# A change to a kernel

A Trainium2 kernel in raw Bass. Each change is traced through the code before it is run; then its result is given, and at the end why.

## The kernel

This version passes the check below. Parts that the changes do not touch are left out, as marked.

~~~python
import concourse.bass as bass
from concourse import mybir
from concourse.alu_op_type import AluOpType as ALU
from contextlib import ExitStack
def flamingo(nc, x, ctx_kv, g_xattn, g_ffn, Wq, bq, Wk, bk, Wv, bv, Wo, bo, w_router, w1, w2, w3, out):
    f32, f32r, i32, bf16 = mybir.dt.float32, mybir.dt.float32r, mybir.dt.int32, mybir.dt.bfloat16
    ACT, AX = mybir.ActivationFunctionType, mybir.AxisListType
    B, SQ, EMB = x.shape
    SK = ctx_kv.shape[2]
    HEADS, HD = 16, EMB // 16
    KC = 3
    KW = SK // KC
    P = 128
    DC = EMB // P
    PAIRS = HEADS // 2
    SKP = SK + 1
    QW = 2 * SQ
    KQ = SKP + QW
    LN_EPS = 1e-5
    ONE_ROW = 96
    NSLOT = 3
    NX = 16
    GB = 4
    NG = B // GB
    NE, _, F = w1.shape
    TOK = B * SQ
    TOP = 2
    FC = (F + P - 1) // P
    TILES = TOP * TOK // P + NE - 1
    PER_E = TOK // P
    ROWS = (NE * PER_E + NE) * P
    EARLY, SNAP = 28, 4
    TW = 64
    NS = 3
    NXG, NY = 6, 4
    NI = 8
    xn_dram = nc.dram_tensor("xn_scratch", (TOK + P, EMB), f32, kind="Internal").ap()
    table = nc.dram_tensor("slot_table", (ROWS, 2), i32, kind="Internal").ap()
    ctx = ExitStack()
    late = ExitStack()
    with ctx, late:
        def sb(name, shape, dt=f32):
            return ctx.enter_context(nc.sbuf_tensor(name, shape, dt))
        def sem(name):
            return ctx.enter_context(nc.semaphore(name))
        ident = sb("ident", [P, P])
        head_rows, q_mask = sb("head_rows", [P, 8]), sb("q_mask", [P, 2])
        wq_sb, wk_sb, wv_sb, wo_sb = (sb(n, [P, DC, EMB]) for n in ("wq_sb", "wk_sb", "wv_sb", "wo_sb"))
        bq_sb, bk_sb = sb("bq_sb", [P, DC]), sb("bk_sb", [P, DC])
        bv_col, bo_sb = sb("bv_col", [P, DC]), sb("bo_sb", [SQ, EMB])
        gates_in, tanh_g = sb("gates_in", [SQ, 2]), sb("tanh_g", [SQ, 2])
        bo_gated = sb("bo_gated", [SQ, EMB])
        wr_sb, wr_t = sb("wr_sb", [NE, EMB]), sb("wr_t", [P, DC, NE])
        xa = sb("xa", [SQ, NX, EMB])
        st1, mv1, rstd1 = sb("st1", [SQ, GB, 6]), sb("mv1", [SQ, 2, GB, 2]), sb("rstd1", [SQ, 2, GB])
        half1, lnv1, lnr1, lnt1 = (sb(n, [SQ, GB]) for n in ("half1", "lnv1", "lnr1", "lnt1"))
        st2, mv2, rstd2 = sb("st2", [SQ, 6]), sb("mv2", [SQ, 2, 2]), sb("rstd2", [SQ, 2])
        half2, lnv2, lnr2, lnt2 = (sb(n, [SQ, 1]) for n in ("half2", "lnv2", "lnr2", "lnt2"))
        ctx_t = sb("ctx_t", [P, NSLOT, DC, SK])
        xn, xn_t = sb("xn", [SQ, EMB]), sb("xn_t", [P, DC, SQ])
        q_raw, q_msk = sb("q_raw", [P, DC, SQ]), sb("q_msk", [P, DC, 2, SQ])
        KLO, QHI, KHI, QLO = 0, SKP, KQ, KQ + SKP
        v_sb = sb("v_sb", [KW, NSLOT, KC, HEADS, 32])
        negmax = sb("negmax", [SQ, 2, 2, 4])
        negmax_t = sb("negmax_t", [8, 2, SQ], f32r)
        probs = sb("probs", [KW, 2, KC, 4 * SQ])
        pv_t = sb("pv_t", [P, 4, SQ])
        rsum, o_nat, o_t = sb("rsum", [SQ, HEADS]), sb("o_nat", [SQ, EMB]), sb("o_t", [P, DC, SQ])
        xn2, xn2_t = sb("xn2", [SQ, GB, EMB]), sb("xn2_t", [P, GB, DC, SQ])
        lg = sb("lg", [SQ, 2, GB, NE])
        r_max, r_max2, r_col, r_inv = (sb(n, [SQ, GB]) for n in ("r_max", "r_max2", "r_col", "r_inv"))
        r_eq, r_lg2, r_slot = (sb(n, [SQ, GB, NE]) for n in ("r_eq", "r_lg2", "r_slot"))
        r_exp = sb("r_exp", [SQ, GB * NE + GB])
        r_mask, r_pick = sb("r_mask", [SQ, TOP, GB, NE]), sb("r_pick", [SQ, TOP, GB, NE])
        both = sb("both", [SQ, GB, NE], bf16)
        r_new = sb("r_new", [SQ, NE])
        cum = sb("cum", [SQ, 2, NE], bf16)
        slots = sb("slots", [SQ, TOP * GB])
        slots_i = sb("slots_i", [SQ, 2, TOP * GB], i32)
        pay = sb("pay", [SQ, B, TOP, 2], i32)
        first_e = sb("first_e", [SQ, NE])
        e_cap = sb("e_cap", [SQ, NE])
        before, ones = sb("before", [SQ, SQ], bf16), sb("ones", [SQ, SQ], bf16)
        iota_i, iota_c = sb("iota_i", [P, P], i32), sb("iota_c", [P, P])
        pad_tab = sb("pad_tab", [ROWS // 256, 2, P, 2], i32)
        thresh, floors = sb("thresh", [1, PER_E]), sb("floors", [1, PER_E])
        taken, taken_c = sb("taken", [1, NE + 1]), sb("taken_c", [1, NE])
        n_cmp = sb("n_cmp", [1, NE, PER_E])
        n_tiles, n_rest, ct_a, ct_b, n_gap = (sb(n, [1, NE]) for n in ("n_tiles", "n_rest", "ct_a", "ct_b", "n_gap"))
        e_cmp, e_mul, e_mul2 = (sb(n, [1, TW, NE]) for n in ("e_cmp", "e_mul", "e_mul2"))
        e_tile, s_tile, w_tile, w_pad = (sb(n, [1, TW]) for n in ("e_tile", "s_tile", "w_tile", "w_pad"))
        e_idx, s_idx, w_idx = (sb(n, [1, TW], i32) for n in ("e_idx", "s_idx", "w_idx"))
        idx = sb("idx", [P, NI, 2], i32)
        w1_sb, w3_lo = sb("w1_sb", [P, DC, NE, F]), sb("w3_lo", [P, NE, F])
        split = late.enter_context(nc.sbuf_tensor("split", [P, 2, DC, 2 * KQ], f32r))
        stack = late.enter_context(nc.sbuf_tensor("stack", [ONE_ROW + 1, NSLOT, PAIRS, KQ], f32r))
        late.close()
        w2_sb, w3_hi = sb("w2_sb", [P, FC, NE, EMB]), sb("w3_hi", [P, NE, F])
        xg, xg_t = sb("xg", [P, NXG, EMB]), sb("xg_t", [P, NS, DC, P])
        silu, h, h_t = sb("silu", [P, F]), sb("h", [P, FC * P]), sb("h_t", [P, FC, P])
        y = sb("y", [P, NY, EMB])
        ps = ctx.enter_context(nc.psum_tensor("ps", [P, 8, 512], f32))
        WARM = 56
        MAXB, EXPB, PVB, BA, BB_, BC = 0, 2, 4, 5, 6, 7
        XTB, AB, BB, HTB, YB = 0, 1, 2, 3, 4
        s_ident, s_heads, s_rows = sem("s_ident"), sem("s_heads"), sem("s_rows")
        s_wk, s_wq, s_wv, s_wo, s_bo, s_gate, s_wr = (sem(n) for n in ("s_wk", "s_wq", "s_wv", "s_wo", "s_bo", "s_gate", "s_wr"))
        s_x = [sem(f"s_xload{n}") for n in range(4)]
        s_ctx = [sem(f"s_ctx{n}") for n in range(NSLOT)]
        s_stack = [sem(f"s_stack{n}") for n in range(NSLOT)]
        s_nmrow = [[sem(f"s_nmrow{h}{n}") for n in range(NSLOT)] for h in range(2)]
        s_msk, s_tanh, s_bog, s_link = sem("s_msk"), sem("s_tanh"), sem("s_bog"), sem("s_link")
        s_half1, s_ln1, s_rs1, s_rstd1 = (sem(n) for n in ("s_half1", "s_ln1", "s_rs1", "s_rstd1"))
        s_half2, s_ln2, s_rs2, s_rstd2 = (sem(n) for n in ("s_half2", "s_ln2", "s_rs2", "s_rstd2"))
        s_bv, s_bvb, s_bo_ps = sem("s_bv"), sem("s_bvb"), sem("s_bo_ps")
        s_split0, s_one, s_vpad = sem("s_split0"), sem("s_one"), sem("s_vpad")
        s_met_sp, s_met_gp = sem("s_met_sp"), sem("s_met_gp")
        s_xn, s_xn_ps, s_xn_t, s_xb = sem("s_xn"), sem("s_xn_ps"), sem("s_xn_t"), sem("s_xb")
        s_k_ps, s_khi, s_klo = sem("s_k_ps"), sem("s_khi"), sem("s_klo")
        s_q_ps, s_q_raw, s_qhi, s_qlo = (sem(n) for n in ("s_q_ps", "s_q_raw", "s_qhi", "s_qlo"))
        s_v_ps, s_v = sem("s_v_ps"), sem("s_v")
        s_max_ps, s_max, s_nm_ps, s_nm_t = (sem(n) for n in ("s_max_ps", "s_max", "s_nm_ps", "s_nm_t"))
        s_exp_ps, s_exp, s_pv, s_pv_t = (sem(n) for n in ("s_exp_ps", "s_exp", "s_pv", "s_pv_t"))
        s_ot_ps, s_rsum, s_o_nat, s_on_ps, s_o_t = (sem(n) for n in ("s_ot_ps", "s_rsum", "s_o_nat", "s_on_ps", "s_o_t"))
        s_o_ps, s_x2, s_st2 = sem("s_o_ps"), sem("s_x2"), sem("s_st2")
        s_x2st = [sem(f"s_x2st{n}") for n in range(GB)]
        s_xn2_end = sem("s_xn2_end")
        s_xn2, s_xn2_ps, s_xn2_t, s_lg_ps, s_lg = (sem(n) for n in ("s_xn2", "s_xn2_ps", "s_xn2_t", "s_lg_ps", "s_lg"))
        s_xn2st = [sem(f"s_xn2st{n}") for n in range(GB)]
        s_wr_ps, s_wr_t = sem("s_wr_ps"), sem("s_wr_t")
        s_shift, s_rexp, s_both, s_cum, s_rank = (sem(n) for n in ("s_shift", "s_rexp", "s_both", "s_cum", "s_rank"))
        s_slot, s_slots = sem("s_slot"), sem("s_slots")
        s_pay0, s_pad, s_iota, s_shape = sem("s_pay0"), sem("s_pad"), sem("s_iota"), sem("s_shape")
        s_tab0, s_spare = sem("s_tab0"), sem("s_spare")
        s_scat = [sem(f"s_scat{n}") for n in range(2)]
        s_tot, s_map = sem("s_tot"), sem("s_map")
        s_w13, s_w2 = sem("s_w13"), sem("s_w2")
        s_idx_in = [sem(f"s_idx_in{n}") for n in range(NI)]
        s_xg = [sem(f"s_xg{n}") for n in range(NXG)]
        s_add, s_done = [sem(f"s_add{n}") for n in range(NI)], sem("s_done")
        s_xg_ps, s_xg_t, s_hpad = sem("s_xg_ps"), sem("s_xg_t"), sem("s_hpad")
        s_a, s_b, s_silu, s_h, s_h_ps, s_h_t, s_y_ps, s_y = (sem(f"f_{n}") for n in ("a", "b", "silu", "h", "h_ps", "h_t", "y_ps", "y"))
        FIRST, LAST = -3, B
        SPARE = 32 * DC + 16 * (B - GB * (SNAP + 1))
        LG, RK, CT = 384, 400, 440
        UNITS = [list(range(n, n + GB)) for n in range(0, B, GB)]
        NU = len(UNITS)
        def routed_in(i):
            if i == B - 1:
                return NU - 2
            return (i - 6) // GB if i >= 6 and (i - 6) % GB == 0 and (i - 6) // GB < NU - 2 else None
        def settled_in(i):
            return (i - 7) // GB if i >= 7 and (i - 7) % GB == 0 and (i - 7) // GB < NU - 2 else None
        def placed_before(u):
            return TOP * sum(len(UNITS[n]) for n in range(u % 2, u, 2))
        def placed(n, g):
            return 16 * TOP * sum(len(UNITS[u]) for u in range(g, n, 2))
        def wait(eng, s, v):
            if v > 0:
                eng.wait_ge(s, v)
        def place_of(n):
            return (n - B) % NSLOT
        def max_banks(c, t):
            return (BB_, BC) if c == B - 1 and t in (3, 5) else (MAXB, MAXB + 1)
        def live(n):
            return n if 0 <= n < B else None
        def xrow(n):
            return xa[:, n % NX, :]
        def bc_e(ap):
            return ap.rearrange("p (b o) -> p b o", o=1).broadcast_to([SQ, GB, NE])
        def bc_b(ap):
            return ap.rearrange("p (o e) -> p o e", o=1).broadcast_to([SQ, GB, NE])
        block = ctx.enter_context(nc.Block())
        @block.sync
        def _(sp):
            def load_ctx(b):
                wait(sp, s_v_ps, KC * (b - NSLOT + 1))
                sp.dma_start(ctx_t[:, b % NSLOT, :, :], ctx_kv[b, :, :].rearrange("(c p) s -> p c s", p=P)).then_inc(s_ctx[b % NSLOT], 16)
            def load_x(g):
                if g >= 4:
                    wait(sp, s_xn2, GB * (g - 3))
                    for n in range(GB):
                        wait(sp, s_x2st[n], 16 * (g - 3))
                sp.dma_start(xa[:, GB * g % NX:GB * g % NX + GB, :], x[GB * g:GB * g + GB, :, :].rearrange("b q d -> q b d")).then_inc(s_x[g % 4], 16)
            load_x(0)
            sp.dma_start(wq_sb[:, :, :], Wq.rearrange("(k p) n -> p k n", p=P)).then_inc(s_wq, 16)
            load_ctx(0)
            sp.dma_start(wk_sb[:, :, :], Wk.rearrange("(k p) n -> p k n", p=P)).then_inc(s_wk, 16)
            sp.dma_start(bq_sb[:, :], bq.rearrange("(k p) -> p k", p=P), allow_slow_non_contiguous=True).then_inc(s_wq, 16)
            sp.dma_start(bk_sb[:, :], bk.rearrange("(k p) -> p k", p=P), allow_slow_non_contiguous=True).then_inc(s_wk, 16)
            sp.dma_start(wv_sb[:, :, :], Wv.rearrange("(k p) n -> p k n", p=P)).then_inc(s_wv, 16)
            load_ctx(1)
            load_ctx(2)
            def store_x2(b):
                wait(sp, s_st2, b + 1)
                sp.dma_start(out[SQ * b:SQ * b + SQ, :], xrow(b)).then_inc(s_x2st[b % GB], 16)
            def store_xn2(r):
                if r == GB * (SNAP + 1):
                    sp.wait_ge(s_spare, SPARE)
                sp.wait_ge(s_xn2 if r < B - 1 else s_xn2_end, min(r + 1, B - 1) if r < B - 1 else 1)
                sp.dma_start(xn_dram[SQ * r:SQ * r + SQ, :], xn2[:, r % GB, :]).then_inc(s_xn2st[r % GB], 16)
            def load_idx(t):
                at = sp.value_load(s_idx[0:1, t:t + 1], min_val=0, max_val=ROWS // P - 1)
                if t >= NI:
                    sp.wait_ge(s_y, t - NI + 1)
                sp.dma_start(idx[:, t % NI, :], table.rearrange("(t p) c -> t p c", p=P)[bass.ds(at, 1), :, :].rearrange("t p c -> p (t c)")
                             ).then_inc(s_idx_in[t % NI], 16)
            def load_w2(c):
                n = min(P, F - P * c)
                sp.dma_start(w2_sb[0:n, c, :, :], w2[:, P * c:P * c + n, :].rearrange("e p d -> p e d")).then_inc(s_w2, 16)
            for i in range(FIRST, LAST + 1):
# ... lines 212 to 272 left out
            for t in range(TILES):
                sp.wait_ge(s_add[t % NI], 16 * (t // NI + 1))
                sp.sem_inc(s_done, 1)
                if t + NI == EARLY:
                    sp.wait_ge(s_map, 2)
                    for g in range(2):
# ... lines 279 to 283 left out
        def _(gp):
# ... lines 285 to 306 left out
            def nm_rows(c, half):
                wait(gp, s_nm_t, 2 * c + half + 1)
                wait(gp, s_exp_ps, 12 * (c - NSLOT + 1))
                gp.sem_inc(s_met_gp, 1)
                dst = stack[ONE_ROW:ONE_ROW + 1, place_of(c), 4 * half:4 * half + 4, :].bitcast(f32)
                for h in range(2):
                    gp.dma_start(dst[:, :, SKP + SQ * h:SKP + SQ * h + SQ],
                                 negmax_t[4 * h:4 * h + 4, half, :].bitcast(f32)).then_inc(s_nmrow[half][c % NSLOT], 16)
            def place(u, j, k):
                gp.wait_ge(s_slots, u + 1)
                gp.sem_inc(s_met_gp, 1)
                gp.indirect_dma_start(table, bass.IndirectOffsetOnAxis(ap=slots_i[:, u % 2, GB * k + j:GB * k + j + 1], axis=0),
                                      pay[:, UNITS[u][j], k, :], None).then_inc(s_scat[u % 2], 16)
            def step(i):
# ... lines 321 to 325 left out
                if r is not None:
# ... lines 327 to 329 left out
                    wait(gp, s_xn2st[r % GB], 16 * (r // GB))
                    gp.tensor_scalar(xn2[:, r % GB, :], xrow(r), mv2[:, r % 2, 0:1], rstd2[:, r % 2:r % 2 + 1], ALU.subtract, ALU.mult).then_inc(s_xn2, 1)
                if i == B - 1:
                    gp.wait_ge(s_exp_ps, 12 * (B - 1))
# ... lines 334 to 349 left out
                if a is not None:
# ... lines 351 to 355 left out
                    for h in range(2):
                        mask = q_mask[:, h:h + 1].broadcast_to([P, DC * SQ]).rearrange("p (k q) -> p k q", k=DC)
                        gp.tensor_tensor(q_msk[:, :, h, :], q_raw[:, :, :], mask, ALU.mult)
                        last = gp.tensor_tensor(split[:, a % 2, :, QHI + SQ * h:QHI + SQ * h + SQ], q_raw[:, :, :], mask, ALU.mult)
                    last.then_inc(s_qhi, 1)
                    gp.wait_ge(s_qhi, a + 1)
                    gp.tensor_tensor(split[:, a % 2, :, QLO:QLO + QW], q_msk[:, :, :, :].rearrange("p k h q -> p k (h q)"),
                                     split[:, a % 2, :, QHI:QHI + QW].bitcast(f32), ALU.subtract).then_inc(s_qlo, 1)
                if u is not None:
                    gp.wait_ge(s_pv, 4 * b + 3)
# ... lines 366 to 379 left out
            def stored(n_batches):
                for n in range(GB):
                    gp.wait_ge(s_xn2st[n], 16 * (n_batches // GB))
                    gp.wait_ge(s_x2st[n], 16 * (n_batches // GB))
                gp.sem_inc(s_met_gp, 1)
            def gather(t):
                gp.wait_ge(s_idx_in[t % NI], 16 * (t // NI + 1))
                wait(gp, s_xg_ps, t - NXG + 1)
                gp.sem_inc(s_met_gp, 1)
                gp.indirect_dma_start(xg[:, t % NXG, :], None, xn_dram, bass.IndirectOffsetOnAxis(ap=idx[:, t % NI, 0:1], axis=0)
                                      ).then_inc(s_xg[t % NXG], 16)
            def add(t):
                if t > 0:
                    done = gp.value_load(w_idx[0:1, t:t + 1], min_val=1, max_val=TILES)
                    gp.wait_ge(s_done, done)
                gp.wait_ge(s_y, t + 1)
                gp.sem_inc(s_met_gp, 1)
                gp.indirect_dma_start(out, bass.IndirectOffsetOnAxis(ap=idx[:, t % NI, 0:1], axis=0), y[:, t % NY, :], None,
                                      compute_op=ALU.add).then_inc(s_add[t % NI], 16)
            AHEAD = 4
# ... lines 400 to 402 left out
            for t in range(0, TILES + 1):
                if t + AHEAD == EARLY:
                    gp.wait_ge(s_spare, SPARE)
                    stored(B)
# ... lines 407 to 413 left out
        def _(act):
            def load_x(g):
                act.dma_start(xa[:, GB * g:GB * g + GB, :], x[GB * g:GB * g + GB, :, :].rearrange("b q d -> q b d")).then_inc(s_x[g], 16)
            def load_out_weights(g):
                for m in range(2):
                    act.dma_start(wo_sb[64 * g + 32 * m:64 * g + 32 * m + 32, :, :],
                                  Wo.rearrange("(m k g r) n -> m g r k n", m=2, k=2, g=2)[m, g, :, :, :]).then_inc(s_wo, 16)
                    act.dma_start(bv_col[64 * g + 32 * m:64 * g + 32 * m + 32, :],
                                  bv.rearrange("(m k g r) -> m g r k", m=2, k=2, g=2)[m, g, :, :], allow_slow_non_contiguous=True).then_inc(s_bv, 16)
            act.dma_start(gates_in[:, 0:1], g_xattn.rearrange("(a b) -> a b", a=1).broadcast_to([SQ, 1])).then_inc(s_gate, 16)
            act.dma_start(gates_in[:, 1:2], g_ffn.rearrange("(a b) -> a b", a=1).broadcast_to([SQ, 1])).then_inc(s_gate, 16)
            act.wait_ge(s_gate, 32)
            act.activation(tanh_g[:, :], gates_in[:, :], ACT.Tanh).then_inc(s_tanh, 1)
            act.preload_act_table_set("natural_log_exp_and_others")
            def root1(g):
                act.wait_ge(s_half1, g + 1)
                act.activation(lnv1[:, :], half1[:, :], ACT.Ln, scale=-2.0).then_inc(s_ln1, 1)
                act.wait_ge(s_ln1, g + 1)
                act.activation(lnr1[:, :], lnv1[:, :], ACT.Exp, scale=-0.5).then_inc(s_rs1, 1)
            def turned(t):
                act.wait_ge(s_xg_ps, t + 1)
                wait(act, s_b, t - NS + 1)
                act.activation(xg_t[:, t % NS, :, :], ps[:, XTB, 0:DC * P], ACT.Copy).then_inc(s_xg_t, 1)
            def root2(r):
                act.wait_ge(s_half2, r + 1)
                act.activation(lnv2[:, :], half2[:, :], ACT.Ln, scale=-2.0).then_inc(s_ln2, 1)
                act.wait_ge(s_ln2, r + 1)
                act.activation(lnr2[:, :], lnv2[:, :], ACT.Exp, scale=-0.5).then_inc(s_rs2, 1)
            def route_exp(u):
                act.wait_ge(s_shift, u + 1)
                act.activation(r_exp[:, :], r_exp[:, :], ACT.Exp).then_inc(s_rexp, 1)
            def value_out(s, ch, bank):
                act.wait_ge(s_v_ps, KC * s + ch + 1)
                if ch == 0:
                    wait(act, s_pv, 4 * (s - NSLOT + 1))
                act.activation(v_sb[:, s % NSLOT, ch, :, 0:HD], ps[0:KW, bank, 0:EMB].rearrange("p (h d) -> p h d", d=HD), ACT.Copy).then_inc(s_v, 1)
# ... lines 450 to 453 left out
            def step(i):
                e, b, c, s, a = (live(i + n) for n in (-1, 0, 1, 2, 3))
                r = i - 2 if 0 <= i - 2 < B - 1 else None
                for k in range(12):
# ... lines 458 to 491 left out
                    if k == 6 and a is not None:
# ... lines 493 to 497 left out
                        if i == FIRST:
                            load_out_weights(1)
                            act.dma_start(bo_sb[:, :], bo.rearrange("(a b) -> a b", a=1).broadcast_to([SQ, EMB])).then_inc(s_bo, 16)
                            act.dma_start(wr_sb[:, :], w_router).then_inc(s_wr, 16)
                    if k == 7 and s is not None:
# ... lines 503 to 515 left out
            def negmax_out(c, half, bank):
                act.wait_ge(s_nm_ps, 2 * c + half + 1)
                if c > 0:
                    act.wait_ge(s_nmrow[half][(c - 1) % NSLOT], 32 * ((c - 1) // NSLOT + 1))
                act.activation(negmax_t[:, half, :], ps[0:8, bank, 0:SQ], ACT.Copy).then_inc(s_nm_t, 1)
            def stack_first(groups):
                act.wait_ge(s_split0, 1)
                act.wait_ge(s_klo, DC)
                act.wait_ge(s_qlo, 1)
                src, dst = split[:, 0, :, :].bitcast(f32), stack[:, place_of(0), :, :].bitcast(f32)
                for g in groups:
                    rows, pr = slice(32 * g, 32 * g + 32), slice(DC * g, DC * g + DC)
                    act.dma_start(dst[0:32, pr, 0:SKP], src[rows, :, KHI:KHI + SKP]).then_inc(s_stack[0], 16)
                    act.dma_start(dst[0:32, pr, SKP:KQ], src[rows, :, QHI:QHI + QW]).then_inc(s_stack[0], 16)
                    act.dma_start(dst[32:64, pr, :], src[rows, :, KLO:KLO + KQ]).then_inc(s_stack[0], 16)
                    act.dma_start(dst[64:96, pr, :], src[rows, :, KHI:KHI + KQ]).then_inc(s_stack[0], 16)
# ... lines 532 to 538 left out
            def attention_out(e):
                act.wait_ge(s_pv, 4 * e + 4)
                act.wait_ge(s_ot_ps, e)
                act.activation(pv_t[:, :, :], ps[:, PVB, 0:4 * SQ], ACT.Copy).then_inc(s_pv_t, 1)
            def out_turned(e):
                act.wait_ge(s_on_ps, e + 1)
                act.wait_ge(s_o_ps, e)
                act.activation(o_t[:, :, :], ps[:, BA, 0:DC * SQ], ACT.Copy).then_inc(s_o_t, 1)
            def norm_turned(r):
                act.wait_ge(s_xn2_ps, r + 1)
                act.wait_ge(s_lg_ps, r - GB + 1)
                act.activation(xn2_t[:, r % GB, :, :], ps[:, BC, 0:DC * SQ], ACT.Copy).then_inc(s_xn2_t, 1)
# ... lines 551 to 578 left out
        def _(dve):
            chain = [0]
            def link(ins):
                chain[0] += 1
                ins.then_inc(s_link, 1)
                dve.wait_ge(s_link, chain[0])
            def halve1(g):
                dve.tensor_scalar(half1[:, :], mv1[:, g % 2, :, 1], LN_EPS, -0.5, ALU.add, ALU.mult).then_inc(s_half1, 1)
            def polish1(g):
                dve.wait_ge(s_rs1, g + 1)
                link(dve.tensor_tensor(lnt1[:, :], lnr1[:, :], lnr1[:, :], ALU.mult))
                link(dve.tensor_tensor(lnt1[:, :], lnt1[:, :], half1[:, :], ALU.mult))
                dve.scalar_tensor_tensor(out=rstd1[:, g % 2, :], in0=lnt1[:, :], scalar=1.5, in1=lnr1[:, :], op0=ALU.add,
                                         op1=ALU.mult).then_inc(s_rstd1, 1)
                dve.wait_ge(s_rstd1, g + 1)
            def polish2(r):
                dve.wait_ge(s_rs2, r + 1)
                link(dve.tensor_tensor(lnt2[:, :], lnr2[:, :], lnr2[:, :], ALU.mult))
                link(dve.tensor_tensor(lnt2[:, :], lnt2[:, :], half2[:, :], ALU.mult))
                dve.scalar_tensor_tensor(out=rstd2[:, r % 2:r % 2 + 1], in0=lnt2[:, :], scalar=1.5, in1=lnr2[:, :], op0=ALU.add,
                                         op1=ALU.mult).then_inc(s_rstd2, 1)
            def route(u, part):
# ... lines 601 to 606 left out
                def over_e(ap):
                    return ap.rearrange("p (b o) -> p b o", o=1).broadcast_to([SQ, n, NE])
                def over_b(ap):
                    return ap.rearrange("p (o e) -> p o e", o=1).broadcast_to([SQ, n, NE])
                if part == 0:
                    link(dve.tensor_reduce(top, lgu, axis=AX.X, op=ALU.max))
                    link(dve.tensor_tensor(eq, lgu, over_e(top), ALU.is_equal))
                    link(dve.tensor_tensor(eq, eq, over_b(first_e[:, :]), ALU.mult))
                    link(dve.tensor_reduce(col, eq, axis=AX.X, op=ALU.max))
                    link(dve.tensor_tensor(r_mask[:, 0, 0:n, :], eq, over_e(col), ALU.is_equal))
                    link(dve.scalar_tensor_tensor(out=lg2, in0=r_mask[:, 0, 0:n, :], scalar=-1e30, in1=lgu, op0=ALU.mult, op1=ALU.add))
                if part == 1:
                    link(dve.tensor_reduce(top2, lg2, axis=AX.X, op=ALU.max))
                    link(dve.tensor_tensor(eq, lg2, over_e(top2), ALU.is_equal))
                    link(dve.tensor_tensor(eq, eq, over_b(first_e[:, :]), ALU.mult))
                    link(dve.tensor_reduce(col, eq, axis=AX.X, op=ALU.max))
                    link(dve.tensor_tensor(r_mask[:, 1, 0:n, :], eq, over_e(col), ALU.is_equal))
                    wait(dve, s_rank, u)
                    dve.tensor_tensor(bothu, r_mask[:, 0, 0:n, :], r_mask[:, 1, 0:n, :], ALU.add).then_inc(s_both, 1)
                if part == 2:
                    wait(dve, s_rexp, u)
                    dve.tensor_tensor(expu, lgu, over_e(top), ALU.subtract)
                    dve.tensor_tensor(exp2, top2, top, ALU.subtract).then_inc(s_shift, 1)
                    dve.wait_ge(s_both, u + 1)
                    link(dve.tensor_reduce(r_new[:, :], bothu.rearrange("p b e -> p e b"), axis=AX.X, op=ALU.add))
# ... lines 632 to 660 left out
            link(dve.tensor_reduce(q_mask[:, :], head_rows[:, :].rearrange("p (g h) -> p h g", h=2), axis=AX.X, op=ALU.add))
            dve.tensor_scalar(q_mask[:, :], q_mask[:, :], float(HD) ** -0.5, None, ALU.mult).then_inc(s_msk, 1)
            dve.wait_ge(s_x[0], 16)
            for n in range(GB):
# ... lines 665 to 671 left out
            def step(i):
                e, c, a = live(i - 1), live(i + 1), live(i + 3)
                r = i - 2 if 0 <= i - 2 < B - 1 else None
                routed = routed_in(i)
                settled = settled_in(i)
                for k in range(12):
                    if k == 0 and a is not None:
                        wait(dve, s_xn_ps, a)
                        dve.tensor_scalar(xn[:, :], xrow(a), mv1[:, a // GB % 2, a % GB, 0:1], rstd1[:, a // GB % 2, a % GB:a % GB + 1],
                                          ALU.subtract, ALU.mult).then_inc(s_xn, 1)
                    if k == 4 and e is not None:
                        dve.wait_ge(s_ot_ps, e + 1)
                        heads = ps[0:SQ, BA, :].rearrange("p (h c) -> p h c", c=32)
                        dve.reciprocal(rsum[:, :], heads[:, :, HD]).then_inc(s_rsum, 1)
                        dve.wait_ge(s_rsum, e + 1)
                        wait(dve, s_on_ps, e)
                        dve.tensor_tensor(o_nat[:, :].rearrange("p (h d) -> p h d", d=HD), heads[:, :, 0:HD],
                                          rsum[:, :].rearrange("p (h o) -> p h o", o=1).broadcast_to([SQ, HEADS, HD]), ALU.mult).then_inc(s_o_nat, 1)
                    if k == 10 and e is not None:
                        dve.wait_ge(s_o_ps, e + 1)
                        dve.wait_ge(s_xb, e + 1)
                        dve.scalar_tensor_tensor(out=xrow(e), in0=ps[0:SQ, BA, 0:EMB], scalar=tanh_g[:, 0:1], in1=xrow(e),
                                                 op0=ALU.mult, op1=ALU.add).then_inc(s_x2, 1)
                    if k in (5, 10) and a is not None:
                        m = k // 10
                        dve.wait_ge(s_khi, DC * a + m + 1)
                        dve.scalar_tensor_tensor(out=split[:, a % 2, m, KLO:KLO + SK], in0=ps[:, BB_ if m else BC, 0:SK], scalar=bk_sb[:, m:m + 1],
                                                 in1=split[:, a % 2, m, KHI:KHI + SK].bitcast(f32), op0=ALU.add,
                                                 op1=ALU.subtract).then_inc(s_klo, 1)
                    if k % 3 != 2 and c is not None:
                        t = k // 3 * 2 + k % 3
                        half, p4 = t // 4, t % 4
                        dve.wait_ge(s_max_ps, 8 * c + t + 1)
                        if p4 == 0:
                            wait(dve, s_nm_ps, 2 * c + half - 1)
                        m1, m2 = max_banks(c, t)
                        dve.tensor_reduce(negmax[:, half, :, p4], ps[0:SQ, m1:m2 + 1, 0:SK], axis=AX.X, op=ALU.max, negate=True).then_inc(s_max, 1)
                    if k == 10 and e is not None:
                        dve.wait_ge(s_x2, e + 1)
                        dve.bn_stats(st2[:, :], xrow(e)).then_inc(s_st2, 1)
                    if k == 1 and r is not None:
                        polish2(r)
                    if k == 1 and i % GB == 0 and 1 <= i // GB + 1 < NG:
                        polish1(i // GB + 1)
                    if k == 8 and i % GB in (2, 3):
                        g = (i + 6) // GB if i % GB == 2 else (i + 5) // GB
                        if 1 <= g < NG:
                            first = 0 if i % GB == 2 else 2
                            dve.wait_ge(s_x[g % 4], 16 * (g // 4 + 1))
                            for n in (first, first + 1):
                                last = dve.bn_stats(st1[:, n, :], xrow(GB * g + n))
                            link(last)
                            for n in (first, first + 1):
                                last = dve.bn_aggr(mv1[:, g % 2, n, :], st1[:, n, :])
                            if first:
                                link(last)
                                halve1(g)
                    if k == 11 and e is not None:
                        dve.wait_ge(s_st2, e + 1)
                        wait(dve, s_xn2, e - 1)
                        link(dve.bn_aggr(mv2[:, e % 2, :], st2[:, :]))
                        dve.tensor_scalar(half2[:, :], mv2[:, e % 2, 1:2], LN_EPS, -0.5, ALU.add, ALU.mult).then_inc(s_half2, 1)
                    if k == 11 and i == GB * SNAP + 7:
                        dve.wait_ge(s_tot, 1)
                        counted(BB_, CT, floors)
                    if i in (GB * SNAP + 8, GB * SNAP + 9) and k in (2, 5, 8):
                        early_map(3 * (i - GB * SNAP - 8) + (2, 5, 8).index(k))
                    if k == 11 and r is not None:
                        dve.wait_ge(s_lg_ps, r + 1)
                        dve.tensor_copy(lg[:, r // GB % 2, r % GB, :], ps[0:SQ, BB_, LG:LG + NE]).then_inc(s_lg, 1)
                    if routed is not None and k in (2, 5, 8):
                        if k == 2:
                            dve.wait_ge(s_lg, GB * routed + GB)
                        route(routed, (2, 5, 8).index(k))
                    if routed is not None and k == 11:
                        route(routed, 3)
                    if settled is not None and k in (2, 5):
                        route(settled, 4 if k == 2 else 5)
                if i == -2:
                    dve.wait_ge(s_tanh, 1)
                    dve.wait_ge(s_bo, 16)
                    link(dve.tensor_scalar(bo_gated[:, :], bo_sb[:, :], tanh_g[:, 0:1], None, ALU.mult))
                    dve.wait_ge(s_bv, 64)
                    for n in range(DC):
                        last = dve.tensor_scalar(o_t[:, n, :], head_rows[:, 0:1].broadcast_to([P, SQ]), 0.0, bv_col[:, n:n + 1], ALU.mult, ALU.add)
                    last.then_inc(s_bvb, 1)
                    dve.wait_ge(s_bo_ps, 1)
                    dve.scalar_tensor_tensor(out=bo_gated[:, :], in0=ps[0:SQ, BA, 0:EMB], scalar=tanh_g[:, 0:1], in1=bo_gated[:, :],
                                             op0=ALU.mult, op1=ALU.add).then_inc(s_bog, 1)
                if i == 2:
                    dve.wait_ge(s_iota, 1)
                    link(dve.tensor_copy(iota_c[:, :], iota_i[:, :]))
                    dve.tensor_scalar(first_e[:, :], iota_c[0:SQ, 0:NE], -1.0, float(NE), ALU.mult, ALU.add)
                    dve.tensor_scalar(e_cap[:, :], iota_c[0:SQ, 0:NE], float(PER_E * P), None, ALU.mult)
                    dve.tensor_scalar(floors[:, :], iota_c[0:1, 0:PER_E], float(P), P - 0.5, ALU.mult, ALU.add)
                    link(dve.tensor_scalar(thresh[:, :], iota_c[0:1, 0:PER_E], float(P), None, ALU.mult))
            tile_no = iota_c[0:1, 0:TW]
            def counted(bank, col, limits):
                counts = ps[0:1, bank, col:col + NE].rearrange("p (e o) -> p e o", o=1).broadcast_to([1, NE, PER_E])
                link(dve.tensor_tensor(n_cmp[:, :, :], counts, limits[:, :].rearrange("p (o n) -> p o n", o=1).broadcast_to([1, NE, PER_E]), ALU.is_gt))
            def summed(src):
                link(dve.tensor_copy(ct_a[:, :], src[:, :]))
                old, new, d = ct_a, ct_b, 1
                while d < NE:
                    dve.tensor_copy(new[:, 0:d], old[:, 0:d])
                    link(dve.tensor_tensor(new[:, d:NE], old[:, d:NE], old[:, 0:NE - d], ALU.add))
                    old, new, d = new, old, 2 * d
                return old
            def over_t(ap, n):
                return ap.rearrange("p (o e) -> p o e", o=1).broadcast_to([1, n, NE])
            def owners(ends, n):
                link(dve.tensor_tensor(e_cmp[:, 0:n, :], over_t(ends, n), tile_no[:, 0:n].rearrange("p (t o) -> p t o", o=1).broadcast_to([1, n, NE]), ALU.is_le))
                dve.tensor_reduce(e_tile[:, 0:n], e_cmp[:, 0:n, :], axis=AX.X, op=ALU.add)
            def shifted(gaps, n):
                link(dve.tensor_tensor(e_mul[:, 0:n, :], e_cmp[:, 0:n, :], over_t(gaps, n), ALU.mult))
                link(dve.tensor_reduce(s_tile[:, 0:n], e_mul[:, 0:n, :], axis=AX.X, op=ALU.add))
            def behind(sizes, n):
                link(dve.tensor_tensor(e_mul2[:, 0:n, :], e_cmp[:, 0:n, :], over_t(sizes, n), ALU.mult))
                link(dve.tensor_reduce(w_tile[:, 0:n], e_mul2[:, 0:n, :], axis=AX.X, op=ALU.add))
            def early_map(part):
                n = EARLY
                if part == 0:
                    link(dve.tensor_reduce(n_tiles[:, :], n_cmp[:, :, :], axis=AX.X, op=ALU.add))
                    full = summed(n_tiles)
                    link(dve.tensor_scalar(taken_c[:, :], full[:, :], float(EARLY), None, ALU.min))
                if part == 1:
                    dve.memset(taken[:, NE:NE + 1], 0.0)
                    dve.tensor_copy(taken[:, 0:1], taken_c[:, 0:1])
                    link(dve.tensor_tensor(taken[:, 1:NE], taken_c[:, 1:NE], taken_c[:, 0:NE - 1], ALU.subtract))
                    link(dve.tensor_scalar(n_gap[:, :], taken[:, 0:NE], -1.0, float(PER_E), ALU.mult, ALU.add))
                if part == 2:
                    owners(taken_c[:, :], n)
                if part == 3:
                    shifted(n_gap[:, :], n)
                if part == 4:
                    behind(taken[:, 0:NE], n)
                if part == 5:
                    dve.tensor_copy(e_idx[:, 0:n], e_tile[:, 0:n])
                    link(dve.tensor_tensor(s_tile[:, 0:n], s_tile[:, 0:n], tile_no[:, 0:n], ALU.add))
                    link(dve.tensor_scalar(w_tile[:, 0:n], w_tile[:, 0:n], 1.0, None, ALU.max))
                    dve.tensor_copy(s_idx[:, 0:n], s_tile[:, 0:n])
                    dve.tensor_copy(w_idx[:, 0:n], w_tile[:, 0:n]).then_inc(s_map, 1)
            def late_map(part):
                rest = TILES - EARLY
                if part == 0:
                    dve.wait_ge(s_tot, 2)
                    counted(BC, 0, thresh)
                    link(dve.tensor_reduce(n_tiles[:, :], n_cmp[:, :, :], axis=AX.X, op=ALU.add))
                    link(dve.tensor_scalar(n_tiles[:, :], n_tiles[:, :], 1.0, None, ALU.max))
                    dve.tensor_tensor(n_gap[:, :], taken[:, 1:NE + 1], n_tiles[:, :], ALU.subtract)
                    link(dve.tensor_tensor(n_rest[:, :], n_tiles[:, :], taken[:, 0:NE], ALU.subtract))
                    link(dve.tensor_scalar(n_gap[:, :], n_gap[:, :], float(PER_E), None, ALU.add))
                if part == 1:
                    ends = summed(n_rest)
                    dve.tensor_scalar(w_pad[:, :], tile_no, ends[:, NE - 1:NE], 0.0, ALU.subtract, ALU.max)
                    owners(ends[:, :], rest)
                if part == 2:
                    shifted(n_gap[:, :], rest)
                    behind(n_rest[:, :], rest)
                    link(dve.tensor_scalar(e_tile[:, 0:rest], e_tile[:, 0:rest], float(NE - 1), None, ALU.min))
                    link(dve.scalar_tensor_tensor(out=s_tile[:, 0:rest], in0=s_tile[:, 0:rest], scalar=taken[:, 0:1], in1=tile_no[:, 0:rest], op0=ALU.add, op1=ALU.add))
                    link(dve.scalar_tensor_tensor(out=w_tile[:, 0:rest], in0=w_tile[:, 0:rest], scalar=float(EARLY), in1=w_pad[:, 0:rest], op0=ALU.add, op1=ALU.add))
                    dve.tensor_copy(e_idx[:, EARLY:TILES], e_tile[:, 0:rest])
                    dve.tensor_copy(s_idx[:, EARLY:TILES], s_tile[:, 0:rest])
                    dve.tensor_copy(w_idx[:, EARLY:TILES], w_tile[:, 0:rest]).then_inc(s_map, 1)
            def heads_out(e):
                dve.wait_ge(s_ot_ps, e + 1)
                heads = ps[0:SQ, BA, :].rearrange("p (h c) -> p h c", c=32)
                dve.reciprocal(rsum[:, :], heads[:, :, HD]).then_inc(s_rsum, 1)
                dve.wait_ge(s_rsum, e + 1)
                dve.wait_ge(s_on_ps, e)
                dve.tensor_tensor(o_nat[:, :].rearrange("p (h d) -> p h d", d=HD), heads[:, :, 0:HD],
                                  rsum[:, :].rearrange("p (h o) -> p h o", o=1).broadcast_to([SQ, HEADS, HD]), ALU.mult).then_inc(s_o_nat, 1)
            def residual(e):
                dve.wait_ge(s_o_ps, e + 1)
                dve.wait_ge(s_xb, e + 1)
                dve.scalar_tensor_tensor(out=xrow(e), in0=ps[0:SQ, BA, 0:EMB], scalar=tanh_g[:, 0:1], in1=xrow(e),
                                         op0=ALU.mult, op1=ALU.add).then_inc(s_x2, 1)
                dve.wait_ge(s_x2, e + 1)
                dve.bn_stats(st2[:, :], xrow(e)).then_inc(s_st2, 1)
                dve.wait_ge(s_st2, e + 1)
                dve.wait_ge(s_xn2, e - 1)
                link(dve.bn_aggr(mv2[:, e % 2, :], st2[:, :]))
                dve.tensor_scalar(half2[:, :], mv2[:, e % 2, 1:2], LN_EPS, -0.5, ALU.add, ALU.mult).then_inc(s_half2, 1)
            def last_norm(r):
                polish2(r)
                dve.wait_ge(s_rstd2, r + 1)
                dve.wait_ge(s_xn2_ps, r - GB + 1)
                dve.wait_ge(s_xn2st[r % GB], 16 * (r // GB))
                dve.tensor_scalar(xn2[:, r % GB, :], xrow(r), mv2[:, r % 2, 0:1], rstd2[:, r % 2:r % 2 + 1], ALU.subtract, ALU.mult).then_inc(s_xn2_end, 1)
            def take_logits(r):
                dve.wait_ge(s_lg_ps, r + 1)
                dve.tensor_copy(lg[:, r // GB % 2, r % GB, :], ps[0:SQ, BB_, LG:LG + NE]).then_inc(s_lg, 1)
            for i in range(FIRST, LAST):
                step(i)
            polish2(B - 2)
            for t in range(TILES + 1):
                if t == 2:
                    residual(B - 1)
                if t < TILES:
                    dve.wait_ge(s_silu, t + 1)
                    dve.wait_ge(s_b, t + 1)
                    wait(dve, s_h_ps, t)
                    dve.tensor_tensor(h[:, 0:F], silu[:, :], ps[:, BB, 0:F], ALU.mult).then_inc(s_h, 1)
                if t == 0:
                    route(NU - 2, 4)
                    heads_out(B - 1)
                    route(NU - 2, 5)
                if t == 2:
                    take_logits(B - 2)
                if t == 3:
                    take_logits(B - 1)
                    dve.wait_ge(s_lg, B)
                    route(NU - 1, 0)
                if t > 0:
                    dve.wait_ge(s_y_ps, t)
                    dve.wait_ge(s_idx_in[(t - 1) % NI], 16 * ((t - 1) // NI + 1))
                    if t - 1 >= NY:
                        dve.wait_ge(s_done, t - NY)
                    dve.tensor_scalar(y[:, (t - 1) % NY, :], ps[:, YB, 0:EMB], idx[:, (t - 1) % NI, 1:2].bitcast(f32), None, ALU.mult).then_inc(s_y, 1)
                if t == 2:
                    last_norm(B - 1)
                if t == 3:
                    route(NU - 1, 1)
                    route(NU - 1, 2)
                if t == 5:
                    route(NU - 1, 3)
                    route(NU - 1, 4)
                    route(NU - 1, 5)
                if t in (6, 7, 8):
                    late_map(t - 6)
        @block.tensor
        def _(pe):
            pe.wait_ge(s_ident, 2)
            for n in range(WARM):
                pe.transpose(ps[:, 2, P * (n % 4):P * (n % 4) + P], ident[:, :], ident[:, :])
            def exps(b, k):
                g, ch = k // 3, k % 3
                if k == 0 and b < NSLOT:
                    pe.wait_ge(s_one, b + 1)
                if k % 6 == 0:
                    pe.wait_ge(s_nmrow[k // 6][b % NSLOT], 32 * (b // NSLOT + 1))
                wait(pe, s_exp, 12 * b + k - 1)
                for m in range(2):
                    p = 2 * g + m
                    last = pe.matmul(ps[0:KW, EXPB + k % 2, QW * m:QW * m + QW],
                                     stack[:, place_of(b), p, KW * ch:KW * ch + KW], stack[:, place_of(b), p, SKP:KQ], start=True, stop=True)
                last.then_inc(s_exp_ps, 1)
            def values(b, g):
                pe.wait_ge(s_exp, 12 * b + 3 * g + 3)
                if g == 0:
                    if b == 0:
                        pe.wait_ge(s_vpad, 1)
                    pe.wait_ge(s_v, KC * (b + 1))
                    wait(pe, s_pv_t, b)
                for ch in range(KC):
                    for j in range(4):
                        head = 8 * (j // 2) + 2 * g + j % 2
                        last = pe.matmul(ps[32 * j:32 * j + 32, PVB, SQ * g:SQ * g + SQ], v_sb[:, b % NSLOT, ch, head, :],
                                         probs[:, g % 2, ch, SQ * j:SQ * j + SQ], start=(ch == 0), stop=(ch == KC - 1))
                last.then_inc(s_pv, 1)
            def maxes(c, t):
                if t == 0:
                    pe.wait_ge(s_stack[c % NSLOT], 256 * (c // NSLOT + 1))
                if c == B - 1 and t in (3, 4, 5, 6):
                    if t == 3:
                        pe.wait_ge(s_v, KC * B)
                        pe.wait_ge(s_nm_t, 2 * B - 2)
                    pe.wait_ge(s_max, 8 * c + t - 1)
                else:
                    wait(pe, s_max, 8 * c + t)
                for h in range(2):
# ... lines 944 to 946 left out
            def value_proj(s, ch, bank):
                for n in range(DC):
                    last = pe.matmul(ps[0:KW, bank, 0:EMB], ctx_t[:, s % NSLOT, n, KW * ch:KW * ch + KW], wv_sb[:, n, :], start=(n == 0), stop=(n == DC - 1))
                last.then_inc(s_v_ps, 1)
            def key_proj(a, m, bank):
                for n in range(DC):
                    last = pe.matmul(ps[:, bank, 0:SK], wk_sb[:, n, P * m:P * m + P], ctx_t[:, a % NSLOT, n, :], start=(n == 0), stop=(n == DC - 1))
                last.then_inc(s_k_ps, 1)
            def negmax_turn(c, half, bank):
                pe.wait_ge(s_max, 8 * c + 4 * half + 4)
                pe.transpose(ps[0:8, bank, 0:SQ], negmax[:, half, :, :].rearrange("p a b -> p (a b)"), ident[0:SQ, 0:SQ]).then_inc(s_nm_ps, 1)
            def turn2(r, bank):
                for m in range(DC):
                    last = pe.transpose(ps[:, bank, SQ * m:SQ * m + SQ], xn2[:, r % GB, P * m:P * m + P], ident[0:SQ, 0:SQ])
                last.then_inc(s_xn2_ps, 1)
            def logits(r, bank, col):
                pe.wait_ge(s_xn2_t, r + 1)
                for m in range(DC):
                    last = pe.matmul(ps[0:SQ, bank, col:col + NE], xn2_t[:, r % GB, m, :], wr_t[:, m, :], start=(m == 0), stop=(m == DC - 1))
                last.then_inc(s_lg_ps, 1)
# ... lines 967 to 1118 left out
            def turn_rows(t):
                pe.wait_ge(s_xg[t % NXG], 16 * (t // NXG + 1))
                wait(pe, s_xg_t, t)
                for k in range(DC):
                    last = pe.transpose(ps[:, XTB, P * k:P * k + P], xg[:, t % NXG, P * k:P * k + P], ident[:, :])
                last.then_inc(s_xg_ps, 1)
# ... lines 1125 to 1128 left out
            def attention_out(e):
                pe.wait_ge(s_x2, e)
                pe.wait_ge(s_pv_t, e + 1)
                for g in range(4):
                    last = pe.transpose(ps[0:SQ, BA, P * g:P * g + P], pv_t[:, g, :], ident[:, :])
                last.then_inc(s_ot_ps, 1)
            def out_turned(e):
                pe.wait_ge(s_o_nat, e + 1)
                for m in range(DC):
                    last = pe.transpose(ps[:, BA, SQ * m:SQ * m + SQ], o_nat[:, P * m:P * m + P], ident[0:SQ, 0:SQ])
                last.then_inc(s_on_ps, 1)
            def out_proj(e):
                pe.wait_ge(s_o_t, e + 1)
                for n in range(DC):
                    last = pe.matmul(ps[0:SQ, BA, 0:EMB], o_t[:, n, :], wo_sb[:, n, :], start=(n == 0), stop=(n == DC - 1))
                last.then_inc(s_o_ps, 1)
            def total():
                pe.wait_ge(s_cum, NU)
                pe.matmul(ps[0:1, BC, 0:NE], ones[:, 0:1], cum[:, (NU - 1) % 2, :], start=True, stop=True).then_inc(s_tot, 1)
            pe.wait_ge(s_map, 1)
            pe.wait_ge(s_hpad, 1)
            def inner(t, w, bank, e, s):
                for k in range(DC):
                    last = pe.matmul(ps[:, bank, 0:F], xg_t[:, t % NS, k, :], w[k][:, bass.ds(e, 1), :].rearrange("p e f -> p (e f)"),
                                     start=(k == 0), stop=(k == DC - 1))
                last.then_inc(s, 1)
            e_m = None
            for t in range(TILES + 1):
# ... lines 1157 to 1202 left out
                if o >= 0:
# ... lines 1204 to 1208 left out
                    for c in range(FC):
                        n = min(P, F - P * c)
                        last = pe.matmul(ps[:, YB, 0:EMB], h_t[0:n, c, :], w2_sb[0:n, c, bass.ds(e_o, 1), :].rearrange("p e d -> p (e d)"),
                                         start=(c == 0), stop=(c == FC - 1))
                    last.then_inc(s_y_ps, 1)
_INS = ['x', 'ctx_1024', 'g_xattn', 'g_ffn', 'L0_xattn_Wq', 'L0_xattn_bq', 'L0_xattn_Wk', 'L0_xattn_bk', 'L0_xattn_Wv',
        'L0_xattn_bv', 'L0_xattn_Wo', 'L0_xattn_bo', 'L0_ffn_w_router', 'L0_ffn_w1', 'L0_ffn_w2', 'L0_ffn_w3']
def kernel(**inputs):
# ... lines 1217 to 1221 left out
    for name in _INS:
# ... lines 1223 to 1227 left out
        args.append(nc.dram_tensor(f"in_{name}_dram", a.shape, mybir.dt.from_np(a.dtype), kind="ExternalInput").ap())
    b, q, d = inputs['x'].shape
    args.append(nc.dram_tensor("out_0_dram", (b * q + 128, d), mybir.dt.float32, kind="ExternalOutput").ap())
# ... lines 1231 to 1234 left out
~~~

## The check

Each version is built for the chip and then run in the instruction-level simulator with its race detector on. The run must end, and the outputs must be finite and agree with the reference within bounds. A version can fail by a data race, a semaphore race, a deadlock, NaN or inf, wrong values, a read of memory that it has not written, or a refusal by the build. The simulator fills memory that was never written with NaN and refuses most reads of bytes that still belong to an earlier tile. The race detector takes semaphore waits and drains, with what follows from them, as order. Queue order serves between TensorE's matmuls and transposes, except in the row-tile case below; on another engine it does not order a compute instruction's write after an earlier compute instruction's read, whatever the distance. It also counts as data races, when nothing orders them, two engines on one PSUM bank and 32-partition quadrant, reads included; two matmuls from different row tiles of one tiling mode into one bank and quadrant; and two Pool instructions in which different Q7 cores both read or both write the same 16 partitions, the cores being counted from each operand's start partition. A wait on an engine's compute instruction covers its earlier compute instructions. Most reads of SBUF or PSUM bytes last written under another tensor's name are refused, padding included.

## Change 1, to the kernel above

~~~diff
--- before.py
+++ after.py
@@ -88,7 +88,8 @@
         n_cmp = sb("n_cmp", [1, NE, PER_E])
         n_tiles, n_rest, ct_a, ct_b, n_gap = (sb(n, [1, NE]) for n in ("n_tiles", "n_rest", "ct_a", "ct_b", "n_gap"))
         e_cmp, e_mul, e_mul2 = (sb(n, [1, TW, NE]) for n in ("e_cmp", "e_mul", "e_mul2"))
-        e_tile, s_tile, w_tile, w_pad = (sb(n, [1, TW]) for n in ("e_tile", "s_tile", "w_tile", "w_pad"))
+        e_tile, s_tile, w_tile, w_pad, real_no = (sb(n, [1, TW]) for n in ("e_tile", "s_tile", "w_tile", "w_pad", "real_no"))
+        n_pad, pad_at = sb("n_pad", [1, 1]), sb("pad_at", [1, 1])
         e_idx, s_idx, w_idx = (sb(n, [1, TW], i32) for n in ("e_idx", "s_idx", "w_idx"))
         idx = sb("idx", [P, NI, 2], i32)
         w1_sb, w3_lo = sb("w1_sb", [P, DC, NE, F]), sb("w3_lo", [P, NE, F])
@@ -779,8 +780,8 @@
                 return old
             def over_t(ap, n):
                 return ap.rearrange("p (o e) -> p o e", o=1).broadcast_to([1, n, NE])
-            def owners(ends, n):
-                link(dve.tensor_tensor(e_cmp[:, 0:n, :], over_t(ends, n), tile_no[:, 0:n].rearrange("p (t o) -> p t o", o=1).broadcast_to([1, n, NE]), ALU.is_le))
+            def owners(ends, n, at):
+                link(dve.tensor_tensor(e_cmp[:, 0:n, :], over_t(ends, n), at[:, 0:n].rearrange("p (t o) -> p t o", o=1).broadcast_to([1, n, NE]), ALU.is_le))
                 dve.tensor_reduce(e_tile[:, 0:n], e_cmp[:, 0:n, :], axis=AX.X, op=ALU.add)
             def shifted(gaps, n):
                 link(dve.tensor_tensor(e_mul[:, 0:n, :], e_cmp[:, 0:n, :], over_t(gaps, n), ALU.mult))
@@ -800,7 +801,7 @@
                     link(dve.tensor_tensor(taken[:, 1:NE], taken_c[:, 1:NE], taken_c[:, 0:NE - 1], ALU.subtract))
                     link(dve.tensor_scalar(n_gap[:, :], taken[:, 0:NE], -1.0, float(PER_E), ALU.mult, ALU.add))
                 if part == 2:
-                    owners(taken_c[:, :], n)
+                    owners(taken_c[:, :], n, tile_no)
                 if part == 3:
                     shifted(n_gap[:, :], n)
                 if part == 4:
@@ -823,14 +824,18 @@
                     link(dve.tensor_scalar(n_gap[:, :], n_gap[:, :], float(PER_E), None, ALU.add))
                 if part == 1:
                     ends = summed(n_rest)
-                    dve.tensor_scalar(w_pad[:, :], tile_no, ends[:, NE - 1:NE], 0.0, ALU.subtract, ALU.max)
-                    owners(ends[:, :], rest)
+                    link(dve.tensor_scalar(n_pad[:, :], ends[:, NE - 1:NE], -1.0, float(rest), ALU.mult, ALU.add))
+                    dve.tensor_scalar(pad_at[:, :], n_pad[:, :], taken[:, 0:1], float(NE * PER_E), ALU.subtract, ALU.add)
+                    dve.tensor_scalar(w_pad[:, :], tile_no, n_pad[:, :], None, ALU.is_lt)
+                    link(dve.tensor_scalar(real_no[:, :], tile_no, n_pad[:, :], None, ALU.subtract))
+                    owners(ends[:, :], rest, real_no[:, :])
                 if part == 2:
                     shifted(n_gap[:, :], rest)
                     behind(n_rest[:, :], rest)
-                    link(dve.tensor_scalar(e_tile[:, 0:rest], e_tile[:, 0:rest], float(NE - 1), None, ALU.min))
-                    link(dve.scalar_tensor_tensor(out=s_tile[:, 0:rest], in0=s_tile[:, 0:rest], scalar=taken[:, 0:1], in1=tile_no[:, 0:rest], op0=ALU.add, op1=ALU.add))
-                    link(dve.scalar_tensor_tensor(out=w_tile[:, 0:rest], in0=w_tile[:, 0:rest], scalar=float(EARLY), in1=w_pad[:, 0:rest], op0=ALU.add, op1=ALU.add))
+                    link(dve.scalar_tensor_tensor(out=s_tile[:, 0:rest], in0=s_tile[:, 0:rest], scalar=taken[:, 0:1], in1=real_no[:, 0:rest], op0=ALU.add, op1=ALU.add))
+                    link(dve.scalar_tensor_tensor(out=s_tile[:, 0:rest], in0=w_pad[:, 0:rest], scalar=pad_at[:, :], in1=s_tile[:, 0:rest], op0=ALU.mult, op1=ALU.add))
+                    link(dve.scalar_tensor_tensor(out=w_tile[:, 0:rest], in0=w_tile[:, 0:rest], scalar=n_pad[:, :], in1=tile_no[:, 0:rest], op0=ALU.add, op1=ALU.min))
+                    link(dve.tensor_scalar(w_tile[:, 0:rest], w_tile[:, 0:rest], float(EARLY), None, ALU.add))
                     dve.tensor_copy(e_idx[:, EARLY:TILES], e_tile[:, 0:rest])
                     dve.tensor_copy(s_idx[:, EARLY:TILES], s_tile[:, 0:rest])
                     dve.tensor_copy(w_idx[:, EARLY:TILES], w_tile[:, 0:rest]).then_inc(s_map, 1)
~~~

### Trace

1. The diff, hunk by hunk.
   - Hunk 1: new SBUF tensors `real_no` [1, 64], `n_pad` [1, 1] and `pad_at` [1, 1], all fp32.
   - Hunk 2: `owners` takes a third argument `at` in place of the fixed `tile_no`.
   - Hunk 3: `early_map` part 2 passes `tile_no`.
   - Hunk 4, `late_map` part 1: `w_pad` becomes a 0/1 flag. `n_pad`, `pad_at` and `real_no` are computed, and `owners` compares against `real_no`.
   - Hunk 4, part 2: the clamp of `e_tile` goes. `s_tile` takes two operations and `w_tile` takes an add/min and then an add of EARLY. `e_idx`, `s_idx`, `w_idx` and `s_map` are untouched in form.

2. Allocation. `real_no` takes 256 bytes per partition and the other two 4 bytes each before padding. F, SK, SQ and B are not printed, so no total can be formed, and the growth is small. The new tensors come before `split` and `stack`, and also before `w2_sb`, which reuses their region after `late.close()`. All of these shift equally, so the overlap between old and new names is unchanged.

3. Early call. `owners(taken_c[:, :], n, tile_no)` slices `at[:, 0:n]` of `iota_c[0:1, 0:TW]`, the same operand as before. The early map is identical.

4. Values in part 1. With rest = TILES - 28, R = `ends[NE-1]` is the number of remaining real tiles. `n_pad` = -R + rest. Can it be negative? The real tile total is the sum of max(1, ceil(c/128)). Each term is at most c/128 plus something below 1, or exactly 1 for c = 0, and some count is positive. The sum is therefore strictly below TOP*TOK/P + NE, hence at most TILES. It is also at least TOP*TOK/P, so 0 <= n_pad <= NE-1. This takes the early part as holding exactly 28 tiles, an assumption the early map already makes.

5. Expert indices. `real_no` = tile_no - n_pad. Example: rest = 20, n_pad = 5, R = 15.
   - At j = 0, real_no = -5. Every end is >= 0, so `is_le` gives 0 throughout and `e_tile` = 0.
   - At j = 5, real_no = 0, the first real tile; experts with nothing left are counted past.
   - At j = 19, real_no = 14 < 15, so the last end is not counted and `e_tile` <= NE-1.
   Does dropping the `min` let NE through? No: real_no never exceeds R-1 within 0:rest.

6. Slot indices for real tiles. The gaps sum `taken[e+1] - n_tiles[e] + PER_E` over passed experts. Adding `taken[0]` and real_no gives e*PER_E + taken[e] + (real_no - start of e). That is the old formula with its index counted from the first real tile. `w_pad` is 0 there, so the second operation adds nothing.

7. Slot indices for padding tiles. `pad_at` = n_pad - taken0 + NE*PER_E. At j = 2 of the example the first operation gives 0 + taken0 + (2 - 5). Adding pad_at gives 2 + NE*PER_E. The largest is NE*PER_E + n_pad - 1 <= NE*PER_E + NE - 2, below the `value_load` maximum ROWS // P - 1 = NE*PER_E + NE - 1. The old code's padding reached NE*PER_E + (j - R), starting at the same block, so the same table rows are read.

8. Wait counts. `w_tile` = min(behind + n_pad, tile_no) + 28.
   - Padding: behind = 0, so min(5, j) = j for j < 5 and w = 28 + j = t. Each padding tile waits for all earlier adds, as rows of the padding block require.
   - First real tile, j = 5: w = 33, all five padding tiles done.
   - Expert e later on: w = 28 + 5 + tiles of experts before it, which is <= t because behind <= real_no.
   Does any pair on shared rows lose its order? Tiles of one expert hold distinct tokens and only its last one is partly filled; tiles of different experts are ordered by behind. This closes.

9. Deadlock. `add(t)` waits for `s_done` >= w with w <= t. SP increments after `s_add[t % NI]` in tile order, and its `load_idx` of t+8 needs `s_y` >= t+1, already reached once tile t was added. `y` for tile t waits `s_done` >= t + 1 - NY. Nothing points forward to an unissued add. Values lie in 1..TILES, so the `value_load` bounds hold. The wait for `s_map` 2 is at t = 20, and `late_map` ends in DVE's t = 8 pass. Some SP lines there are left out, but the diff does not touch them.

10. Same-engine order on VectorE. The Trainium skill (VectorE page) warns that the DRAIN does not make a same-engine read after a write safe.
   - `summed` ends in a `link`, so `ends` is complete before `n_pad`; `n_pad` is linked before `pad_at`, `w_pad` and `real_no` read it.
   - `pad_at` and `w_pad` are unlinked themselves, but the next `link(real_no)` covers earlier instructions. `owners` reads `real_no` after that.
   - `e_tile`'s reduce is unlinked. The four links in `shifted` and `behind` precede the `e_idx` copy, so removing the linked clamp exposes nothing.

11. Part 2 in order. `s_tile` is linked by `shifted`, then by its first operation, then by the second, which reads `w_pad` and `pad_at`. `w_tile` is linked by `behind`, then after the min, then after the EARLY add. The three copies follow. The last carries `s_map`, whose wait covers the earlier two.

12. Writes after reads. `w_pad`, `real_no`, `n_pad` and `pad_at` are each written once. `e_cmp`, `e_tile`, `s_tile` and `w_tile` were last read in the early map, with many linked waits since. The early copies read columns 0:28 of `s_tile` and `w_tile` and were followed by links in later route and map work.

13. Operand legality. All new operands are fp32 in SBUF on partition 0, so both tensor inputs share a quadrant. `n_pad[:, :]`, `pad_at[:, :]` and `taken[:, 0:1]` are [1, 1] pointer scalars; the one beside a float immediate has the form the old `w_pad` line had. Are all bytes written before use? `real_no` and `w_pad` are written over 64 columns from `tile_no`, and `taken[0]` by the early map. This closes.

14. Consumers of `e_idx` = 0. PE picks weights with `bass.ds(e, 1)`; 0 is in range. Those register loads are partly left out, but they take any valid expert and a zero is ordinary. A padding tile's gathered rows and weights come from the same table block as before, so its contribution is unchanged and only its place in the sequence moves.

15. Weighing. No fault was followed to a failure. The riskiest new accesses are the padding tiles' accumulating adds, now amid live ones; the line `op0=ALU.add, op1=ALU.min` on `w_tile`, giving w = t for padding and n_pad extra for real tiles, closes them. The remaining doubt is the unformed space total and the unprinted lines. The forecast is that the version passes.

Verdict before the run: it passes the check (chance of passing: 88 in 100).

### Result

The version passed the check. It also gave the right result on a Trainium2 chip.

## Why change 1 passed

A near version failed with a data race:

~~~text
RaceCondition: Single-core race (core 0)
READ(out_0_dram) without proper synchronization with prior op WRITE(out_0_dram) that updates s_add3 to 128, but this READ only waited on s_add3 >= 112. Both are SDMA packets (numbered per (queue, engine) ring, over the whole run, in the order their producers registered them): prior is packet #314 on SWDGE queue 0 (qPoolDynamic) engine 6; current is packet #315 on SWDGE queue 0 (qPoolDynamic) engine 6: same ring (engine 6), but no packet from #314 up to (not including) #315 carries DMB, and a bit on the later packet itself orders nothing before it. Remedy: DMB on the earlier packet (or one betw [cut]
[cut]
~~~

From that version to this one (the hunks that bear on the fault; 3 others are left out):

~~~diff
--- before.py
+++ after.py
@@ -824,13 +825,16 @@
                 if part == 1:
                     ends = summed(n_rest)
-                    dve.tensor_scalar(w_pad[:, :], tile_no, ends[:, NE - 1:NE], None, ALU.is_lt)
-                    owners(ends[:, :], rest)
+                    link(dve.tensor_scalar(n_pad[:, :], ends[:, NE - 1:NE], -1.0, float(rest), ALU.mult, ALU.add))
+                    dve.tensor_scalar(pad_at[:, :], n_pad[:, :], taken[:, 0:1], float(NE * PER_E), ALU.subtract, ALU.add)
+                    dve.tensor_scalar(w_pad[:, :], tile_no, n_pad[:, :], None, ALU.is_lt)
+                    link(dve.tensor_scalar(real_no[:, :], tile_no, n_pad[:, :], None, ALU.subtract))
+                    owners(ends[:, :], rest, real_no[:, :])
                 if part == 2:
                     shifted(n_gap[:, :], rest)
                     behind(n_rest[:, :], rest)
-                    link(dve.tensor_scalar(e_tile[:, 0:rest], e_tile[:, 0:rest], float(NE - 1), None, ALU.min))
-                    link(dve.scalar_tensor_tensor(out=s_tile[:, 0:rest], in0=s_tile[:, 0:rest], scalar=taken[:, 0:1], in1=tile_no[:, 0:rest], op0=ALU.add, op1=ALU.add))
-                    link(dve.scalar_tensor_tensor(out=w_tile[:, 0:rest], in0=w_tile[:, 0:rest], scalar=float(EARLY), in1=w_pad[:, 0:rest], op0=ALU.add, op1=ALU.mult))
-                    link(dve.tensor_scalar(w_tile[:, 0:rest], w_tile[:, 0:rest], 1.0, None, ALU.max))
+                    link(dve.scalar_tensor_tensor(out=s_tile[:, 0:rest], in0=s_tile[:, 0:rest], scalar=taken[:, 0:1], in1=real_no[:, 0:rest], op0=ALU.add, op1=ALU.add))
+                    link(dve.scalar_tensor_tensor(out=s_tile[:, 0:rest], in0=w_pad[:, 0:rest], scalar=pad_at[:, :], in1=s_tile[:, 0:rest], op0=ALU.mult, op1=ALU.add))
+                    link(dve.scalar_tensor_tensor(out=w_tile[:, 0:rest], in0=w_tile[:, 0:rest], scalar=n_pad[:, :], in1=tile_no[:, 0:rest], op0=ALU.add, op1=ALU.min))
+                    link(dve.tensor_scalar(w_tile[:, 0:rest], w_tile[:, 0:rest], float(EARLY), None, ALU.add))
                     dve.tensor_copy(e_idx[:, EARLY:TILES], e_tile[:, 0:rest])
                     dve.tensor_copy(s_idx[:, EARLY:TILES], s_tile[:, 0:rest])
~~~

The riskiest place is the order of the accumulating DMAs into `out`. `add(t)` waits for `s_done` to reach `w_idx[t]`, so every pair of tiles that names a common row and is fewer than four tiles apart needs a large enough value there; the `y` buffer wait orders the others.

The near version set `w_pad` to 1 for real tiles and 0 for padding. It multiplied by it (`op1=ALU.mult`) and took `max` with 1.0, so a padding tile at the end waited only for `s_done` >= 1. Its message fits: `s_add3` reaches 128 at tile 59 (59 % 8 = 3, eighth increment), while the later accumulate's read had waited only for 112, tile 51. The later one is likely padding tile 60, 61 or 62, because the `y` buffer wait gives only `s_done` >= t - 3. The message does not name the tiles.

Here `n_pad` puts padding first in the late part, and `op0=ALU.add, op1=ALU.min` followed by adding `EARLY` gives padding w = t, all earlier adds. Real tiles get 28 + n_pad + `behind`, so they wait for all padding. The kernel before change 1 had w = t for padding through `tile_no - ends`.

The deciding rule is the Trainium skill's DMA page: wait for the earlier DMA's semaphore before an accumulating DMA touches the same bytes. The message states the same need in the checker.

The trace in hindsight. The forecast was right. Step 8 decided it: w = t for padding and 28 + `n_pad` + `behind` for real tiles, which recounts correctly.

Step 14 is false in "its contribution is unchanged and only its place in the sequence moves". The expert changes too: the old clamp gave `NE - 1`, and now `e_tile` is 0. The product stays harmless if the table's routing weights there are zero, or if its rows are the 128 spare rows that `out` has beyond the tokens; that table's filling is left out.

Step 8's "as rows of the padding block require" and its claim of distinct tokens per expert also rest on left-out table code. Step 4 assumes that the early part holds exactly 28 tiles. The pass settles the open space total of step 2 and, for the test's inputs, these doubts.

To carry over. When a change reorders tiles that scatter-add into shared rows, recompute each tile's completion wait for padding, first real and last tile, and check that every pair sharing rows is covered by it.
